# A change to a kernel

A Trainium2 kernel in raw Bass. Each change is traced through the code before it is run; then its result is given, and at the end why.

## The inputs

The reference program's inputs, by name, type and shape:

~~~text
x: float32 [16, 256, 256]
ctx_512: float32 [16, 256, 128]
L0_attn_Wq: float32 [256, 256]
L0_attn_Wk: float32 [256, 256]
L0_attn_Wv: float32 [256, 256]
L0_attn_lambda_params: float32 [4]
L0_attn_g1: float32 [256]
L0_attn_g2: float32 [16]
L0_attn_g3: float32 [256]
L0_attn_W1: float32 [256, 256]
L0_attn_W2: float32 [256, 256]
L0_xattn_Wq: float32 [256, 256]
L0_xattn_bq: float32 [256]
L0_xattn_Wk: float32 [128, 256]
L0_xattn_bk: float32 [256]
L0_xattn_Wv: float32 [128, 256]
L0_xattn_bv: float32 [256]
L0_ffn_wi: float32 [1024, 256]
L0_ffn_bi: float32 [1024]
L0_ffn_wo: float32 [256, 1024]
L0_ffn_bo: float32 [256]
L0_ffn_lora_A: float32 [8, 16, 256]
L0_ffn_lora_B: float32 [8, 1024, 16]
L0_ffn_gate_w: float32 [8, 256]
L0_ffn_gate_b: float32 [8]
~~~

## The kernel

This version passes the check below. Parts that the changes do not touch are left out, as marked.

~~~python
from contextlib import ExitStack
import numpy as np
import concourse.bass as bass
from concourse import mybir
F32 = mybir.dt.float32
F32R = mybir.dt.float32r
BF16 = mybir.dt.bfloat16
ALU = mybir.AluOpType
ACT = mybir.ActivationFunctionType
AX_X = mybir.AxisListType.X
P = 128
UNITS = 16
T = 256
TT = T // P
D = 256
KD = D // P
H, HD = 16, 16
GT = P // H
GROUPS = T // GT
# ... lines 20 to 27 left out
SLOT_FULL = 16 * (UNITS // 2)
class Unit:
    def __init__(self, pair, offset, least):
        self.pair, self.offset = pair, offset
        self.index = 2 * pair + offset
        self.slot = offset % 2
        self.turn = pair + offset // 2
        self.least = least
    def has(self, back):
        return self.least >= back
    def before(self, back):
        return Unit(self.pair, self.offset - back, self.least - back)
def nth(u, per_unit, k, loops=0):
    return u.index * per_unit + (k + loops * UNITS * per_unit)
def landed(u, dmas=1, loops=0):
    return u.turn * (16 * dmas) + 16 * dmas + loops * SLOT_FULL * dmas
def over_units(eng, units, stages):
    last = max(lag for lag, _ in stages)
    deepest = 4 if last <= 2 else 6
    assert last + 2 <= deepest and units % 2 == 0
    def step(t, pair=None):
        for lag, emit in stages:
            if pair is not None:
                emit(Unit(pair, t - lag, deepest - lag))
            elif 0 <= t - lag < units:
                emit(Unit(0, t - lag, t - lag))
    for t in range(deepest):
        step(t)
    with eng.Fori(deepest // 2, units // 2) as pair:
        for t in range(2):
            step(t, pair)
    for t in range(units, units + last):
        step(t)
def decoder(nc, x, ctx_512, Wq, Wk, Wv, lam, g1, g2, g3, W1, W2,
            xWq, xbq, xWk, xbk, xWv, xbv, wi, bi, wo, bo, lora_A, lora_B, gate_w, gate_b, out):
    assert x.shape == (UNITS, T, D)
    with ExitStack() as ctx:
        names = set()
        def sb(name, shape, dt=F32, where=ctx):
            return where.enter_context(nc.sbuf_tensor(name, shape, dt))
        def sem(name):
            assert name not in names
            names.add(name)
            return ctx.enter_context(nc.semaphore(name))
        bank = [ctx.enter_context(nc.psum_tensor(f"bank{i}", [P, 512], F32)) for i in range(8)]
# ... lines 73 to 82 left out
        lbT = pair("lbT", [P, FF])
        gwT = pair("gwT", [P, KD, P])
        identf = sb("identf", [P, P])
        identb = sb("identb", [P, P], BF16)
        g1c = sb("g1c", [P, KD])
# ... lines 88 to 94 stand in the diff
        bqbk = sb("bqbk", [P, 1])
        bqk = sb("bqk", [P, 1])
        qfac = sb("qfac", [P, 1])
        slotmask = sb("slotmask", [P, GT])
        tril = sb("tril", [P, EX, EX])
        mhalf = sb("mhalf", [P, GROUPS])
        qkv_d = nc.dram_tensor("qkv_scratch", (3, UNITS, T, D), F32).ap()
        w_d = nc.dram_tensor("attn_scratch", (UNITS, T, D), F32).ap()
        x1_d = nc.dram_tensor("x1_scratch", (UNITS, T, D), F32).ap()
        x2_d = nc.dram_tensor("x2_scratch", (UNITS, T, D), F32).ap()
# ... lines 105 to 107 left out
        with ExitStack() as a:
            n_in = sb("n_in", [P, 2, D], F32, a)
            nat = {"q": n_in}
            for key in ("k", "v", "w1", "w2", "xq"):
                nat[key] = sb("n_" + key, [P, 2, D], F32, a)
# ... lines 113 to 124 left out
            g2raw = sb("g2raw", [P, H, HD], F32, a)
# ... lines 126 to 131 left out
        s_w = {k: sem("w_" + k) for k in ("early", "late", "small")}
# ... lines 133 to 151 left out
        with ExitStack() as a:
            xin = sb("xin", [P, 2, TT, D], F32, a)
            a_st = sb("a_st", [P, 2, TT, 6], F32, a)
            a_mv = sb("a_mv", [P, 2, TT, 2], F32, a)
            a_ve = sb("a_ve", [P, 2, TT], F32, a)
# ... lines 157 to 163 stand in the diff
        a_qk, a_v, a_negd, a_expd = sem("a_qk"), sem("a_v"), sem("a_negd"), sem("a_expd")
        a_elud, a_fin, a_vcopy = sem("a_elud"), sem("a_fin"), sem("a_vcopy")
        with ExitStack() as a:
            h_k = sb("h_k", [P, 2, 512], F32, a)
            h_v = sb("h_v", [P, 2, 512], F32, a)
            h_q = sb("h_q", [P, 2, 512], F32, a)
# ... lines 170 to 185 stand in the diff
            m_x = sb("m_x", [P, 2, TT, D], F32, a)
            m_sq = sb("m_sq", [P, TT, D], F32, a)
            m_ss = sb("m_ss", [P, TT * H], F32, a)
            m_ms = sb("m_ms", [P, TT * H], F32, a)
            m_rh = sb("m_rh", [P, TT * H], F32, a)
# ... lines 191 to 235 left out
        c_cturned, c_chi, c_clo = sem("c_cturned"), sem("c_chi"), sem("c_clo")
        c_cnhi, c_cnlo = sem("c_cnhi"), sem("c_cnlo")
        c_u, c_uhi, c_ulo = sem("c_u"), sem("c_uhi"), sem("c_ulo")
        c_s, c_mxd, c_mrd, c_nbd, c_pd, c_invd = sem("c_s"), sem("c_mxd"), sem("c_mrd"), sem("c_nbd"), sem("c_pd"), sem("c_invd")
        c_pturned, c_phi, c_plo = sem("c_pturned"), sem("c_phi"), sem("c_plo")
# ... lines 241 to 246 stand in the diff
            f_ve = sb("f_ve", [P, 2, TT], F32, a)
            f_rs = sb("f_rs", [P, 2, TT], F32, a)
            f_xn = sb("f_xn", [P, 2, TT, D], F32, a)
            f_xT = [pair(f"f_xT{i}", [P, KD, T], a) for i in range(2)]
            f_lT = sb("f_lT", [P, T], F32, a)
# ... lines 252 to 271 left out
            f_h1 = sb("f_h1", [P, 2, 512], F32, a)
            f_h2 = sb("f_h2", [P, 2, 512], F32, a)
            f_hs = sb("f_hs", [P, 2, 512], F32, a)
            f_hT = [pair(f"f_hT{i}", [P, FT, T], a) for i in range(2)]
            f_y = sb("f_y", [P, 2, TT, D], F32, a)
# ... lines 277 to 283 stand in the diff
        def blocks(key, rows, k):
            return [nat[key][:, m, k * P:(k + 1) * P] for m in rows]
        jobs = []
        for k in range(KD):
            jobs.append((blocks("q", (0, 1), k) + blocks("k", (0, 1), k), wqkvT, (k, 0, 512), k))
        for k in range(KD):
            jobs.append((blocks("v", (0, 1), k), wqkvT, (k, 512, 768), k))
        for key, dst in (("w1", w1T), ("w2", w2T)):
            jobs.append((blocks(key, (0, 1), 0) + blocks(key, (0, 1), 1), dst, None, None))
# ... lines 293 to 296 left out
        for j in range(0, FT, 2):
            jobs.append((blocks("wo", (0, 1), j) + blocks("wo", (0, 1), j + 1), woT, ("rows", j), None))
# ... lines 299 to 303 left out
        def target(part, at):
            if at is None:
                return part[:, :, :].rearrange("p a b -> p (a b)")
            if at[0] == "rows":
                return part[:, at[1]:at[1] + 2, :].rearrange("p a b -> p (a b)")
# ... lines 309 to 321 stand in the diff
            loads = [(nat["q"][:, m, :], Wq.rearrange("(h e) f -> e h f", e=HD)[8 * m:8 * m + 8]) for m in range(2)]
            loads += [(nat[k], w.rearrange("(m p) f -> p m f", p=P)) for k, w in
                      (("k", Wk), ("v", Wv), ("w1", W1), ("w2", W2), ("xq", xWq), ("xk", xWk), ("xv", xWv))]
            for dst, src in loads:
                sp.dma_start(dst if len(dst.shape) < 3 else dst[:, :, :], src).then_inc(s_w["early"], 16)
            small = [(g1c[:, :], g1.rearrange("(k p) -> p k", p=P)),
# ... lines 328 to 334 stand in the diff
                     (bqc[:, :], xbq.rearrange("(k p) -> p k", p=P)),
                     (bkc[:, :], xbk.rearrange("(k p) -> p k", p=P))]
            for dst, src in small:
                sp.dma_start(dst, src, allow_slow_non_contiguous=True).then_inc(s_w["small"], 16)
            sp.wait_ge(s_gclear, 1)
# ... lines 340 to 344 left out
            for dst, src in late:
                sp.dma_start(dst, src).then_inc(s_w["late"], 16)
            assert (len(loads), len(small), len(late)) == (N_EARLY, N_SMALL, N_LATE)
            sp.wait_ge(s_foldlo, 3)
            sp.wait_ge(s_wlo, len(jobs))
            def load_x(u):
                if u.has(2):
                    sp.wait_ge(ln_norm, nth(u, 1, -1, 0))
                apart(sp)
                sp.dma_start(xin[:, u.slot], x_t[u.index]).then_inc(ln_in[u.slot], 16)
            def store_qkv(u):
                sp.wait_ge(a_fin, nth(u, 2 * 3, 6))
                sp.wait_ge(a_vcopy, nth(u, 1, 1))
                for s in range(3):
                    sp.dma_start(tiles(qkv_d[s])[u.index],
                                 a_out[:, u.slot, :, s * D:(s + 1) * D]).then_inc(a_stored[u.slot], 16)
            over_units(sp, UNITS, [(0, load_x), (2, store_qkv)])
            for i in range(2):
                sp.wait_ge(a_stored[i], 3 * SLOT_FULL)
            def regroup(u, s):
                return qkv_d[s, u.index].rearrange("(g t) (h e) -> t h g e", t=GT, e=HD)
            def load_kv(u):
                if u.has(2):
                    sp.wait_ge(h_part["k"][3], nth(u, 1, -1))
                    sp.wait_ge(h_part["v"][3], nth(u, 1, -1))
                apart(sp)
                for dst, s, landing in ((h_k, 1, h_kin), (h_v, 2, h_vin)):
                    sp.dma_start(dst[:, u.slot].rearrange("p (g e) -> p g e", e=HD), regroup(u, s)).then_inc(landing[u.slot], 16)
            def load_q(u):
                if u.has(2):
                    sp.wait_ge(h_part["q"][3], nth(u, 1, -1))
                apart(sp)
                sp.dma_start(h_q[:, u.slot].rearrange("p (g e) -> p g e", e=HD), regroup(u, 0)).then_inc(h_qin[u.slot], 16)
            def store_w(u):
                sp.wait_ge(h_wd, nth(u, 1, 1))
# ... lines 380 to 386 stand in the diff
                if u.has(2):
                    sp.wait_ge(m_n1d, nth(u, 1, -1))
                    sp.wait_ge(m_xad, nth(u, 1, -1))
                apart(sp)
                sp.dma_start(m_w[:, u.slot], tiles(w_d)[u.index]).then_inc(m_in[u.slot], 16)
                sp.dma_start(m_x[:, u.slot], x_t[u.index]).then_inc(m_in[u.slot], 16)
            def store_x1(u):
                sp.wait_ge(m_yd, nth(u, 1, 1))
                apart(sp)
                sp.dma_start(x1_t[u.index], m_y[:, u.slot]).then_inc(stored[u.slot], 16)
            over_units(sp, UNITS, [(0, load_w), (2, store_x1)])
            for i in range(2):
                sp.wait_ge(stored[i], 2 * SLOT_FULL)
            def load_xc(u):
                if u.has(2):
                    sp.wait_ge(c_xbd, nth(u, 1, -1))
                    apart(sp)
                    sp.wait_ge(ln_norm, nth(u, 1, -1, 1))
                    apart(sp)
                    sp.wait_ge(c_cnlo, nth(u, 1, -1))
                    apart(sp)
                    sp.wait_ge(c_cturned, nth(u, 1, -1))
                apart(sp)
                sp.dma_start(c_x[:, u.slot], x1_t[u.index]).then_inc(ln_in[u.slot], 16)
                sp.dma_start(c_c[:, u.slot], ctx_t[u.index]).then_inc(c_cin[u.slot], 16)
            def store_x2(u):
                sp.wait_ge(c_yd, nth(u, 2, 2))
                apart(sp)
                sp.dma_start(x2_t[u.index], c_y[:, u.slot]).then_inc(stored[u.slot], 16)
# ... lines 416 to 421 stand in the diff
                    apart(sp)
                    sp.wait_ge(f_xbd, nth(u, 1, -1))
                apart(sp)
                sp.dma_start(f_x[:, u.slot], x2_t[u.index]).then_inc(ln_in[u.slot], 16)
            def store_out(u):
                sp.wait_ge(f_yd, nth(u, 2, 2))
                apart(sp)
                sp.dma_start(out_t[u.index], f_y[:, u.slot]).then_inc(stored[u.slot], 16)
            over_units(sp, UNITS, [(0, load_x2), (4, store_out)])
            for i in range(2):
                sp.wait_ge(stored[i], 4 * SLOT_FULL)
        def product(pe, acc, left, right, first=True, last=True, skip=False):
            for n, (a, b) in enumerate(((1, 0), (0, 1), (0, 0))):
# ... lines 435 to 438 left out
        def _(pe):
            pe.wait_ge(s_const, 1)
            pe.wait_ge(s_w["early"], 16 * N_EARLY)
            for n, (blks, _, _, _) in enumerate(jobs):
                if n == EARLY:
                    pe.wait_ge(s_w["late"], 16 * N_LATE)
                if n >= 4:
                    pe.wait_ge(s_stage, n - 3)
                for i, b in enumerate(blks):
# ... lines 448 to 471 left out
            def turn(dst, tile):
                for k in range(KD):
                    for i in range(TT):
                        ins = pe.transpose(dst[:, k * T + i * P:k * T + (i + 1) * P],
# ... lines 476 to 501 left out
            over_units(pe, UNITS, [(2, project), (1, turn_x)])
            pe.wait_ge(a_elud, 2 * UNITS)
            pe.wait_ge(a_vcopy, UNITS)
            PAIRS = [(2, 0), (0, 2), (1, 1), (1, 0), (0, 1), (0, 0)]
            def grouped(acc, wide, parts):
# ... lines 507 to 529 stand in the diff
                if u.has(2):
                    pe.wait_ge(m_lo, nth(u, 1, -1))
                turn(bank[u.slot], m_a2[:, u.slot]).then_inc(m_turned, 1)
            def hidden(u):
                pe.wait_ge(m_lo, nth(u, 1, 1))
# ... lines 535 to 552 left out
            over_units(pe, UNITS, [(2, hidden), (1, turn_attn), (2, mixed)])
            pe.wait_ge(m_yd, UNITS)
            def turn_cx(u):
                pe.wait_ge(c_cin[u.slot], landed(u))
# ... lines 557 to 605 left out
            over_units(pe, UNITS, [(2, scores), (1, turn_cx), (2, turn_p), (2, value), (1, queries), (2, crossed)])
            pe.wait_ge(c_yd, 2 * UNITS)
# ... lines 608 to 612 left out
            def adapters_in(u):
# ... lines 614 to 617 left out
                for n, w in enumerate((gwT, laT)):
# ... lines 619 to 682 left out
            over_units(pe, UNITS, [(2, adapters_in), (3, hidden_a), (2, turn_logits), (4, fed(0)),
                                   (3, hidden_b), (2, turn_masks), (1, turn_f), (4, fed(1))])
        @block.scalar
        def _(act):
            act.wait_ge(s_w["small"], 16 * N_SMALL)
            for n, (blks, _, _, k) in enumerate(jobs):
# ... lines 689 to 692 left out
                act.activation(stage[:, n % 2, 0:width], bank[n % 4][:, 0:width], ACT.Copy,
                               scale=g1c[:, k:k + 1] if k is not None else 1.0).then_inc(s_stage, 1)
            act.wait_ge(s_fold, 1)
            act.activation(flat(xqT[:, :, :]), bank[4][:, :], ACT.Copy).then_inc(s_foldc, 1)
            act.activation(flat(xkT[:, :, :]), bank[5][:, 0:2 * C], ACT.Copy).then_inc(s_foldc, 1)
            act.wait_ge(s_lam, 1)
            act.activation(lexp[:, :], lprod[:, :], ACT.Exp).then_inc(s_lamexp, 1)
            act.wait_ge(s_foldm, 1)
            act.activation(flat(mT[0][:, :, :]), bank[6][:, 0:2 * C], ACT.Copy).then_inc(s_folde, 1)
            act.activation(wbkrow[:, :], bank[7][:, 0:D], ACT.Copy).then_inc(s_folde, 1)
            act.activation(bqbk[:, :], bank[7][:, D:D + 1], ACT.Copy).then_inc(s_folde, 1)
            act.activation(bqk[:, :], bank[7][:, D + 8:D + 9], ACT.Copy).then_inc(s_folde, 1)
            act.activation(xwv[0][:, :], nat["xv"][:, 0, :], ACT.Copy).then_inc(s_folde, 1)
            act.wait_ge(s_foldlo, 3)
            act.wait_ge(s_wlo, len(jobs))
            def a_split(u):
                act.wait_ge(ln_turned, nth(u, 1, 1, 0))
                if u.has(2):
                    act.wait_ge(a_v, nth(u, 1, -1))
                act.activation(flat(a_xT[u.slot][0][:, :, :]), bank[4 * u.slot][:, :], ACT.Copy).then_inc(ln_hi, 1)
            def a_exps(u):
# ... lines 714 to 724 stand in the diff
                act.activation(a_out[:, u.slot, :, 2 * D:3 * D],
                               bank[4 * u.slot + 3][:, :].rearrange("p (i d) -> p i d", i=TT),
                               ACT.Copy).then_inc(a_vcopy, 1)
            over_units(act, UNITS, [(2, a_exps), (1, a_split)])
# ... lines 729 to 767 stand in the diff
                act.wait_ge(m_in[u.slot], landed(u, 2))
                if u.has(1):
                    act.wait_ge(m_ssd, nth(u, 1, 0))
                act.activation(flat(m_sq[:, :, :]), flat(m_w[:, u.slot]), ACT.Square).then_inc(m_sqd, 1)
            def m_squares3(u):
# ... lines 773 to 778 left out
            def m_split(u):
# ... lines 780 to 782 left out
                act.activation(flat(m_aT[u.slot][0][:, :, :]), bank[u.slot][:, :], ACT.Copy).then_inc(m_hi, 1)
# ... lines 784 to 788 left out
            over_units(act, UNITS, [(1, m_squares), (2, m_gelus), (1, m_squares3), (1, m_split)])
            for i in range(2):
                act.wait_ge(stored[i], 2 * SLOT_FULL)
            def c_context(u):
# ... lines 793 to 795 left out
                act.activation(c_cT[u.slot][0][:, :], bank[1][:, 0:T], ACT.Copy).then_inc(c_chi, 1)
            def c_split(u):
# ... lines 798 to 800 left out
                act.activation(flat(c_xT[u.slot][0][:, :, :]), bank[0][:, :], ACT.Copy).then_inc(ln_hi, 1)
            def c_exps(u):
# ... lines 803 to 806 left out
                for i in range(TT):
                    act.activation(c_p[:, i], bank[3][:, i * T:(i + 1) * T], ACT.Exp, bias=c_nb[:, i:i + 1],
                                   accum_out=c_sum[:, i:i + 1]).then_inc(c_pd, 1)
            def c_psplit(u):
# ... lines 811 to 813 left out
                act.activation(flat(c_pT[0][:, :, :]), bank[4][:, :], ACT.Copy).then_inc(c_phi, 1)
            def c_osplit(u):
# ... lines 816 to 818 left out
                act.activation(c_oT[0][:, :], bank[5][:, 0:T], ACT.Copy).then_inc(c_ohi, 1)
            over_units(act, UNITS, [(1, c_context), (2, c_exps), (1, c_split), (2, c_psplit), (2, c_osplit)])
            for i in range(2):
                act.wait_ge(stored[i], 3 * SLOT_FULL)
            def f_split(u):
# ... lines 824 to 826 left out
                act.activation(flat(f_xT[u.slot][0][:, :, :]), bank[0][:, :], ACT.Copy).then_inc(ln_hi, 1)
            def f_adapters(u):
# ... lines 829 to 831 left out
                act.activation(f_lT[:, :], bank[1][:, 0:T], ACT.Copy).then_inc(f_lTd, 1)
                if u.has(2):
                    act.wait_ge(f_adm, nth(u, 3, -3))
                act.activation(f_a[:, u.slot], bank[1][:, T:2 * T], ACT.Copy).then_inc(f_ad_, 1)
            def f_exps(u):
# ... lines 837 to 839 left out
                act.activation(flat(f_ex[:, :, :]), flat(f_sh[:, :, :]), ACT.Exp).then_inc(f_exd, 1)
            def relus(u, j, ready, out_slot, done, back):
                act.wait_ge(ready, nth(u, 4, j + 1))
                if j >= 2 or u.has(1):
                    act.wait_ge(f_hsd, nth(u, 4, j - 1))
                for c in range(2):
                    f = 2 * j + c
                    ins = act.activation(out_slot[:, j % 2, c * T:(c + 1) * T], bank[4 + j][:, c * T:(c + 1) * T],
                                         ACT.Relu, bias=bic[:, f:f + 1])
                ins.then_inc(done, 1)
# ... lines 850 to 859 left out
            over_units(act, UNITS, [(2, f_adapters), (3, relus_a), (2, f_exps), (3, relus_b), (1, f_split)])
        @block.vector
        def _(dve):
# ... lines 863 to 865 left out
            dve.wait_ge(s_w["small"], 16 * N_SMALL)
            dve.tensor_tensor(lprod[:, :], lamt[:, 0:4:2], lamt[:, 1:4:2], ALU.mult).then_inc(s_lam, 1)
            dve.wait_ge(s_small, 1)
            for k in range(2):
                ins = dve.tensor_scalar(bkwide[:, k, :], onesw[:, :], bkc[:, k:k + 1], None, ALU.mult)
            ins.then_inc(s_small, 1)
            for h in range(H):
                dve.tensor_scalar(g2row[:, h, :], g2raw[:, 0, :], 1.0 - LAMBDA_INIT, None, ALU.mult)
            for n, (blks, dst, at, k) in enumerate(jobs):
                width = len(blks) * P
                dve.wait_ge(s_stage, n + 1)
                dve.tensor_copy(target(dst[0], at), stage[:, n % 2, 0:width]).then_inc(s_whi, 1)
                if n % 2:
                    dve.wait_ge(s_whi, n + 1)
                    dve.wait_ge(s_wlo, n)
                    dve.tensor_tensor(target(dst[1], at), stage[:, n % 2, 0:width],
                                      target(dst[0], at).bitcast(F32), ALU.subtract).then_inc(s_wlo, 1)
            dve.wait_ge(s_lamexp, 1)
            dve.tensor_tensor(ldiff[:, :], lexp[:, 1:2], lexp[:, 0:1], ALU.subtract).then_inc(s_lam, 1)
            dve.wait_ge(s_lam, 2)
            dve.tensor_scalar(qfac[:, :], ldiff[:, :], LAMBDA_INIT, HEAD_SCALE, ALU.subtract, ALU.mult).then_inc(s_foldlo, 1)
            dve.wait_ge(s_folde, 5)
            dve.tensor_tensor(flat(mT[1][:, :, :]), bank[6][:, 0:2 * C], flat(mT[0][:, :, :]).bitcast(F32),
                              ALU.subtract).then_inc(s_foldlo, 1)
            dve.tensor_tensor(xwv[1][:, :], nat["xv"][:, 0, :], xwv[0][:, :].bitcast(F32), ALU.subtract).then_inc(s_foldlo, 1)
            dve.wait_ge(s_foldlo, 3)
            dve.wait_ge(s_wlo, len(jobs))
            def moments(u, loops, src, st, mv):
                dve.wait_ge(ln_in[u.slot], landed(u, 1, loops))
                for i in range(TT):
                    ins = dve.bn_stats(st[:, u.slot, i, :], src[:, u.slot, i, :])
                ins.then_inc(ln_stats, 1)
                dve.wait_ge(ln_stats, nth(u, 1, 1, loops))
                apart(dve)
# ... lines 900 to 902 left out
            def normalise(u, loops, src, mv, rs, dst):
                dve.wait_ge(ln_rstd, nth(u, 1, 1, loops))
                for i in range(TT):
                    ins = dve.tensor_scalar(dst[:, u.slot, i, :], src[:, u.slot, i, :], mv[:, u.slot, i, 0:1],
                                            rs[:, u.slot, i:i + 1], ALU.subtract, ALU.mult)
                ins.then_inc(ln_norm, 1)
            def low(u, hi_done, hi, lo, src, done, loops=0):
                dve.wait_ge(hi_done, nth(u, 1, 1, loops))
                dve.tensor_tensor(lo, src, hi.bitcast(F32), ALU.subtract).then_inc(done, 1)
# ... lines 912 to 920 left out
            def a_elus(u):
                for i in range(TT):
                    dve.wait_ge(a_expd, nth(u, 2, i + 1))
                    if u.has(1):
                        dve.wait_ge(a_fin, nth(u, 6, 3 * i - 3))
                    dve.scalar_tensor_tensor(out=a_elu[:, i], in0=bank[4 * u.slot + 1 + i][:, :], scalar=0.0,
                                             in1=a_exp[:, i], op0=ALU.max, op1=ALU.add).then_inc(a_elud, 1)
            over_units(dve, UNITS, [(1, a_moments), (2, a_elus), (1, a_normalise), (1, a_low)])
            for i in range(2):
                dve.wait_ge(a_stored[i], 3 * SLOT_FULL)
            def rest(u, key, src, dst, r):
                dve.wait_ge(h_part[key][0], nth(u, 1, 1))
                if u.has(1):
                    dve.wait_ge(h_part[key][3], nth(u, 1, 0))
                dve.tensor_tensor(h_r[:, r], src, dst[:, 0], ALU.subtract).then_inc(h_part[key][1], 1)
# ... lines 936 to 967 stand in the diff
                dve.wait_ge(m_sqd, nth(u, 1, 1))
                if u.has(1):
                    dve.wait_ge(m_msd, nth(u, 1, 0))
                dve.tensor_reduce(m_ss[:, :], m_sq[:, :, :].rearrange("p i (h e) -> p (i h) e", e=HD),
                                  AX_X, ALU.add).then_inc(m_ssd, 1)
            def m_heads(u):
                dve.wait_ge(m_rhd, nth(u, 1, 1))
                wide = m_rh[:, :].rearrange("p (n o) -> p n o", o=1).broadcast_to([P, TT * H, HD])
                dve.tensor_tensor(m_n1[:, :, :].rearrange("p i (h e) -> p (i h) e", e=HD),
                                  m_w[:, u.slot].rearrange("p i (h e) -> p (i h) e", e=HD), wide, ALU.mult).then_inc(m_n1d, 1)
# ... lines 978 to 980 left out
                for i in range(TT):
                    ins = dve.tensor_tensor(m_at[:, i], m_n1[:, i], g2row[:, :, :].rearrange("p h e -> p (h e)"), ALU.mult)
                ins.then_inc(m_atd, 1)
            def m_third(u):
                dve.wait_ge(m_r3d, nth(u, 1, 1))
                dve.wait_ge(m_s3d, nth(u, 2, 2))
                for i in range(TT):
                    ins = dve.scalar_tensor_tensor(out=m_t3[:, i], in0=m_at[:, i], scalar=m_r3[:, i:i + 1],
                                                   in1=g3row[:, :], op0=ALU.mult, op1=ALU.mult)
# ... lines 990 to 992 left out
            def m_gsplit(u):
# ... lines 994 to 999 left out
                dve.tensor_tensor(lo, m_g[:, u.slot], hi.bitcast(F32), ALU.subtract).then_inc(m_glo, 1)
# ... lines 1001 to 1006 left out
            over_units(dve, UNITS, [(1, m_sums), (2, m_gsplit), (1, m_heads), (1, m_third), (1, m_low), (2, m_residual)])
# ... lines 1008 to 1023 left out
            def c_usplit(u):
# ... lines 1025 to 1029 left out
                dve.scalar_tensor_tensor(out=c_uT[u.slot][1][:, :], in0=bank[2][:, 0:T], scalar=bqk[:, 0:1],
                                         in1=c_uT[u.slot][0][:, :].bitcast(F32), op0=ALU.add,
                                         op1=ALU.subtract).then_inc(c_ulo, 1)
            def c_max(u):
# ... lines 1034 to 1042 left out
                dve.scalar_tensor_tensor(out=c_nb[:, :], in0=c_r[:, u.slot], scalar=bqbk[:, 0:1], in1=c_mr[:, :],
                                         op0=ALU.add, op1=ALU.subtract).then_inc(c_nbd, 1)
# ... lines 1045 to 1050 left out
            def c_residual(u):
# ... lines 1052 to 1056 left out
                for i in range(TT):
                    dve.scalar_tensor_tensor(out=c_y[:, u.slot, i], in0=bank[6 + u.slot][:, i * D:(i + 1) * D],
                                             scalar=c_inv[:, i:i + 1], in1=c_xb[:, u.slot, i],
                                             op0=ALU.mult, op1=ALU.add).then_inc(c_yd, 1)
            over_units(dve, UNITS, [(1, c_moments), (2, c_max), (1, c_clow), (1, c_normalise), (2, c_plow),
# ... lines 1062 to 1076 left out
                ins.then_inc(chain["sem"], 1)
                dve.wait_ge(chain["sem"], nth(u, LINKS, chain["n"]))
            def f_shift(u):
                chain["n"] = 0
                dve.wait_ge(f_lturned, nth(u, 1, 1))
                link(u, dve.tensor_tensor(f_lg[:, :, :], bank[1][:, 0:TT * P].rearrange("p (i e) -> p i e", i=TT)[:, :, 0:EX],
                                          gbrow[:, :].rearrange("p (o e) -> p o e", o=1).broadcast_to([P, TT, EX]), ALU.add))
                link(u, dve.tensor_reduce(f_mx[:, :], f_lg[:, :, :], AX_X, ALU.max))
                dve.tensor_tensor(f_sh[:, :, :], f_lg[:, :, :],
                                  f_mx[:, :].rearrange("p (i o) -> p i o", o=1).broadcast_to([P, TT, EX]),
                                  ALU.subtract).then_inc(f_top1, 1)
            def f_rank(u):
# ... lines 1089 to 1091 left out
                ins = dve.tensor_tensor(f_sc[:, :, :], f_ex[:, :, :],
                                        f_iv[:, :].rearrange("p (i o) -> p i o", o=1).broadcast_to([P, TT, EX]), ALU.mult)
                link(u, ins)
                for i in range(TT):
                    mine = f_sc[:, i, :].rearrange("p (e o) -> p e o", o=1).broadcast_to([P, EX, EX])
                    other = f_sc[:, i, :].rearrange("p (o j) -> p o j", o=1).broadcast_to([P, EX, EX])
# ... lines 1098 to 1100 left out
                for i in range(TT):
                    ins = dve.tensor_tensor(f_eq[:, i], f_eq[:, i], tril[:, :, :], ALU.mult)
# ... lines 1103 to 1110 left out
                for m in range(2):
                    for i in range(TT):
                        ins = dve.tensor_scalar(f_m[:, m, i],
                                                f_rk[:, i, :].rearrange("p (e o) -> p e o", o=1).broadcast_to([P, EX, R]),
                                                float(m), None, ALU.is_equal)
                    ins.then_inc(f_md, 1)
                link(u, dve.scalar_tensor_tensor(out=flat(f_top[:, :, :]), in0=flat(f_rk[:, :, :]), scalar=1.5,
                                                 in1=flat(f_sc[:, :, :]), op0=ALU.is_lt, op1=ALU.mult))
# ... lines 1119 to 1121 left out
                if u.has(1):
                    dve.wait_ge(f_bod, nth(u, 1, 0))
                link(u, dve.tensor_scalar(f_vs2[:, :], f_vs[:, u.slot], 2.0, None, ALU.mult))
                assert chain["n"] == LINKS
                dve.memset(f_iv[:, 0:1], 0.0).then_inc(f_top2, 1)
            def f_masked(u):
# ... lines 1128 to 1131 left out
                for m in range(2):
                    dve.tensor_tensor(f_ad[:, m], f_a[:, u.slot], bank[2][:, m * T:(m + 1) * T], ALU.mult).then_inc(f_adm, 1)
                dve.wait_ge(f_adm, nth(u, 3, 2))
                dve.tensor_tensor(f_ad[:, 1], f_ad[:, 1], f_ad[:, 0], ALU.subtract).then_inc(f_adm, 1)
# ... lines 1136 to 1141 left out
                dve.tensor_tensor(lo, flat(f_ad[:, :, :]), hi.bitcast(F32), ALU.subtract).then_inc(f_adlo, 1)
            def hidden_split(j):
                def emit(u):
# ... lines 1145 to 1150 left out
                    dve.tensor_tensor(lo, f_hs[:, j % 2], hi.bitcast(F32), ALU.subtract).then_inc(f_hlo, 1)
# ... lines 1152 to 1156 left out
            def f_residual(i):
                def emit(u):
                    dve.wait_ge(f_vkd, nth(u, 1, 1))
                    dve.wait_ge(f_o, nth(u, 2, i + 1))
                    if i == 0:
                        dve.wait_ge(f_xbd, nth(u, 1, 1))
                        if u.has(2):
                            dve.wait_ge(stored[u.slot], u.turn * 16 + 3 * SLOT_FULL)
                    dve.scalar_tensor_tensor(out=f_y[:, u.slot, i], in0=bank[3][:, i * D:(i + 1) * D],
                                             scalar=f_vk[:, u.slot, i:i + 1], in1=f_xb[:, u.slot, i],
                                             op0=ALU.mult, op1=ALU.add).then_inc(f_yd, 1)
                return emit
            over_units(dve, UNITS, [(1, f_moments), (3, f_keep), (2, f_shift), (3, hidden_split(0)), (1, f_normalise),
# ... lines 1170 to 1173 left out
        def _(pool):
            pool.memset(identf[:, :], 0.0).then_inc(s_cleared, 1)
            pool.memset(tril[:, :, :], 1.0).then_inc(s_cleared, 1)
            pool.memset(slotmask[:, :], 1.0).then_inc(s_cleared, 1)
# ... lines 1178 to 1182 left out
            pool.affine_select(out=slotmask[:, :], in_=slotmask[:, :], compare_op=ALU.is_ge, fill=0.0, base=0,
                               pattern=[[-H, GT]], channel_multiplier=1).then_inc(s_cleared, 1)
            pool.wait_ge(s_cleared, 4)
            pool.affine_select(out=slotmask[:, :], in_=slotmask[:, :], compare_op=ALU.is_gt, fill=0.0, base=H,
                               pattern=[[H, GT]], channel_multiplier=-1)
            pool.wait_ge(s_const, 1)
            pool.tensor_copy(identb[:, :], identf[:, :])
            for n, (blks, dst, at, k) in enumerate(jobs):
                if n % 2 == 0:
# ... lines 1192 to 1195 left out
                    pool.tensor_tensor(target(dst[1], at), stage[:, n % 2, 0:width],
                                       target(dst[0], at).bitcast(F32), ALU.subtract).then_inc(s_wlo, 1)
            pool.wait_ge(s_foldlo, 3)
            pool.wait_ge(s_wlo, len(jobs))
            def rstd(u, step_sem, ready, src, scale, add, tmp, out_ap, width, done, loops=0):
                pool.wait_ge(*ready)
                apart(pool)
                pool.tensor_scalar(tmp, src, scale, add, ALU.mult, ALU.add).then_inc(step_sem, 1)
                pool.wait_ge(step_sem, nth(u, 1, 1, loops))
                pool.tensor_tensor(out_ap, tmp, mhalf[:, 0:width], ALU.pow).then_inc(done, 1)
            def a_rstds(u):
# ... lines 1207 to 1210 left out
            def a_final(u):
                for i in range(TT):
                    pool.wait_ge(a_elud, nth(u, 2, i + 1))
                    if i == 0 and u.has(2):
                        pool.wait_ge(a_stored[u.slot], u.turn * 48)
                    apart(pool)
# ... lines 1217 to 1238 stand in the diff
                if u.has(1):
                    pool.wait_ge(m_n1d, nth(u, 1, 0))
                rstd(u, m_msd, (m_ssd, nth(u, 1, 1)), m_ss[:, :], 1.0 / HD, RMS_EPS, m_ms[:, :], m_rh[:, :], TT * H, m_rhd)
            def m_rthird(u):
                if u.has(1):
# ... lines 1244 to 1254 left out
            over_units(pool, UNITS, [(1, m_rheads), (1, m_rthird), (1, m_sum)])
# ... lines 1256 to 1262 left out
            def c_natural(u):
                pool.wait_ge(c_cin[u.slot], landed(u))
# ... lines 1265 to 1267 left out
                apart(pool)
                pool.tensor_scalar(hi, flat(c_c[:, u.slot]), 1.0, 0.0, ALU.mult, ALU.add).then_inc(c_cnhi, 1)
                pool.wait_ge(c_cnhi, nth(u, 1, 1))
                pool.tensor_tensor(lo, flat(c_c[:, u.slot]), hi.bitcast(F32), ALU.subtract).then_inc(c_cnlo, 1)
            def c_products(u):
# ... lines 1273 to 1275 left out
                for i in range(TT):
                    ins = pool.tensor_tensor(c_rr[:, i], c_xn[:, u.slot, i], wbkrow[:, :], ALU.mult)
# ... lines 1278 to 1280 left out
                pool.wait_ge(ln_in[u.slot], landed(u, 1, 1))
# ... lines 1282 to 1284 left out
            over_units(pool, UNITS, [(1, c_rstds), (1, c_natural), (1, c_products)])
# ... lines 1286 to 1300 left out
            def f_bias(u):
                pool.wait_ge(f_top2, nth(u, 1, 1))
                apart(pool)
                for i in range(TT):
                    ins = pool.tensor_scalar(f_bo[:, i], borow[:, :], f_vs2[:, i:i + 1], 0.0, ALU.mult, ALU.add)
                ins.then_inc(f_bod, 1)
                pool.wait_ge(f_bod, nth(u, 1, 1))
                pool.wait_ge(ln_in[u.slot], landed(u, 1, 2))
# ... lines 1309 to 1314 stand in the diff
        "L0_attn_g2", "L0_attn_g3", "L0_attn_W1", "L0_attn_W2", "L0_xattn_Wq", "L0_xattn_bq", "L0_xattn_Wk",
        "L0_xattn_bk", "L0_xattn_Wv", "L0_xattn_bv", "L0_ffn_wi", "L0_ffn_bi", "L0_ffn_wo", "L0_ffn_bo",
        "L0_ffn_lora_A", "L0_ffn_lora_B", "L0_ffn_gate_w", "L0_ffn_gate_b"]
def kernel(**inputs):
    import numpy as _np
# ... lines 1320 to 1332 left out
~~~

## The check

Each version is built for the chip and then run in the instruction-level simulator with its race detector on. The run must end, and the outputs must be finite and agree with the reference within bounds. A version can fail by a data race, a semaphore race, a deadlock, NaN or inf, wrong values, a read of memory that it has not written, or a refusal by the build. The simulator fills memory that was never written with NaN and refuses most reads of bytes that still belong to an earlier tile.

## Change 1, to the kernel above

~~~diff
--- before.py
+++ after.py
@@ -88,7 +88,6 @@
         g2row = sb("g2row", [P, H, HD])
         g3row = sb("g3row", [P, D])
         bvrow = sb("bvrow", [P, D])
-        borow = sb("borow", [P, D])
         gbrow = sb("gbrow", [P, EX])
         bic = sb("bic", [P, FT])
         wbkrow = sb("wbkrow", [P, D])
@@ -157,7 +156,6 @@
             a_rs = sb("a_rs", [P, 2, TT], F32, a)
             a_xn = sb("a_xn", [P, 2, TT, D], F32, a)
             a_xT = [pair(f"a_xT{i}", [P, KD, T], a) for i in range(2)]
-            a_neg = sb("a_neg", [P, 2, 512], F32, a)
             a_exp = sb("a_exp", [P, 2, 512], F32, a)
             a_elu = sb("a_elu", [P, 2, 512], F32, a)
             a_out = sb("a_out", [P, 2, TT, 3 * D], F32, a)
@@ -170,16 +168,18 @@
             h_kp = sb("h_kp", [P, 3, 512], BF16, a)
             h_qp = sb("h_qp", [P, 3, 512], BF16, a)
             h_vp = sb("h_vp", [P, 2, 3, 512], BF16, a)
-            h_mp = sb("h_mp", [P, 3, 512], BF16, a)
-            h_r = sb("h_r", [P, 4, 512], F32, a)
-            h_kd = sb("h_kd", [P, 2, 3, GROUPS, GT, HD], BF16, a)
-            h_qd = sb("h_qd", [P, 2, 3, GROUPS, GT, HD], BF16, a)
+            h_mp = sb("h_mp", [P, 2, 3, 512], BF16, a)
+            h_r = sb("h_r", [P, 3, 512], F32, a)
             h_w = sb("h_w", [P, 512], F32, a)
+            h_wide = sb("h_wide", [P, 2, 2, 3, GT, 512], BF16, a)
+            h_kd, h_qd = h_wide[:, 0], h_wide[:, 1]
         h_kin = [sem(f"h_kin{i}") for i in range(2)]
         h_vin = [sem(f"h_vin{i}") for i in range(2)]
         h_qin = [sem(f"h_qin{i}") for i in range(2)]
         h_part = {k: [sem(f"h_{k}_{s}") for s in ("p1", "rest", "p2", "p3")] for k in "kvqm"}
-        h_kdd, h_qdd = sem("h_kdd"), sem("h_qdd")
+        h_zeroed = sem("h_zeroed")
+        h_kdd = [sem(f"h_kdd{i}") for i in range(2)]
+        h_qdd = [sem(f"h_qdd{i}") for i in range(2)]
         h_kv, h_out, h_wd = sem("h_kv"), sem("h_out"), sem("h_wd")
         with ExitStack() as a:
             m_w = sb("m_w", [P, 2, TT, D], F32, a)
@@ -241,6 +241,7 @@
         c_o, c_ohi, c_olo = sem("c_o"), sem("c_ohi"), sem("c_olo")
         c_f, c_yd = sem("c_f"), sem("c_yd")
         with ExitStack() as a:
+            borow = sb("borow", [P, D], F32, a)
             f_x = sb("f_x", [P, 2, TT, D], F32, a)
             f_st = sb("f_st", [P, 2, TT, 6], F32, a)
             f_mv = sb("f_mv", [P, 2, TT, 2], F32, a)
@@ -277,7 +278,7 @@
         f_la, f_lTd, f_ad_, f_lturned = sem("f_la"), sem("f_lTd"), sem("f_acopied"), sem("f_lturned")
         f_top1, f_exd, f_top2, f_vsd, f_md = sem("f_top1"), sem("f_exd"), sem("f_top2"), sem("f_vsd"), sem("f_md")
         f_mT, f_adm, f_adhi, f_adlo = sem("f_mT"), sem("f_adm"), sem("f_adhi"), sem("f_adlo")
-        f_bod, f_vs2d, f_xbd = sem("f_bod"), sem("f_vs2d"), sem("f_xbd")
+        f_bod, f_xbd = sem("f_bod"), sem("f_xbd")
         f_base, f_more = sem("f_base"), sem("f_more")
         f_h1d, f_h2d, f_hsd, f_hhi, f_hlo = sem("f_h1d"), sem("f_h2d"), sem("f_hsd"), sem("f_hhi"), sem("f_hlo")
         f_vkd, f_o, f_yd = sem("f_vkd"), sem("f_o"), sem("f_yd")
@@ -309,13 +310,17 @@
             if at[0] == "flat":
                 return part[:, at[1]:at[1] + 512]
             return part[:, at[0], at[1]:at[2]]
-        N_EARLY, N_SMALL, N_LATE = 9, 10, 12
+        N_EARLY, N_SMALL, N_LATE = 9, 9, 12
         f_chain = sem("f_chain")
         s_passed = sem("waits_passed")
         def apart(eng):
             eng.sem_inc(s_passed, 1)
         def flat(ap):
             return ap.rearrange("p a b -> p (a b)")
+        def by_e(ap):
+            return ap.rearrange("p (g e) -> p e g", e=HD)
+        def in_e(ap):
+            return ap.rearrange("p (e g) -> p e g", e=HD)
         block = ctx.enter_context(nc.Block())
         @block.sync
         def _(sp):
@@ -328,7 +333,6 @@
                      (lamt[:, :], lam.rearrange("(a n) -> a n", a=1).broadcast_to([P, 4])),
                      (g3row[:, :], g3.rearrange("(a n) -> a n", a=1).broadcast_to([P, D])),
                      (bvrow[:, :], xbv.rearrange("(a n) -> a n", a=1).broadcast_to([P, D])),
-                     (borow[:, :], bo.rearrange("(a n) -> a n", a=1).broadcast_to([P, D])),
                      (gbrow[:, :], gate_b.rearrange("(a n) -> a n", a=1).broadcast_to([P, EX])),
                      (g2raw[:, 0, :], g2.rearrange("(a n) -> a n", a=1).broadcast_to([P, HD])),
                      (bic[:, :], bi.rearrange("(k p) -> p k", p=P)),
@@ -380,7 +384,24 @@
                 apart(sp)
                 sp.dma_start(w_d[u.index].rearrange("(g t) (h e) -> t h g e", t=GT, e=HD),
                              h_w[:, :].rearrange("p (g e) -> p g e", e=HD)).then_inc(stored[u.slot], 16)
-            over_units(sp, UNITS, [(0, load_kv), (1, load_q), (3, store_w)])
+            def spread(u, wide, parts, landing):
+                for t in range(GT):
+                    rows = slice(t * H, (t + 1) * H)
+                    sp.dma_start(wide[rows, u.slot, :, t, :], parts[rows]).then_inc(landing[u.slot], 16)
+            def spread_k(u):
+                sp.wait_ge(h_part["k"][3], nth(u, 1, 1))
+                if u.has(2):
+                    sp.wait_ge(h_kv, nth(u, 1, -1))
+                apart(sp)
+                spread(u, h_kd, h_kp, h_kdd)
+            def spread_q(u):
+                sp.wait_ge(h_part["q"][3], nth(u, 1, 1))
+                if u.has(2):
+                    sp.wait_ge(h_out, nth(u, 1, -1))
+                apart(sp)
+                spread(u, h_qd, h_qp, h_qdd)
+            sp.wait_ge(h_zeroed, UNITS)
+            over_units(sp, UNITS, [(0, load_kv), (0, load_q), (2, spread_q), (1, spread_k), (4, store_w)])
             for i in range(2):
                 sp.wait_ge(stored[i], 1 * SLOT_FULL)
             def load_w(u):
@@ -416,6 +437,7 @@
             over_units(sp, UNITS, [(0, load_xc), (2, store_x2)])
             for i in range(2):
                 sp.wait_ge(stored[i], 3 * SLOT_FULL)
+            sp.dma_start(borow[:, :], bo.rearrange("(a n) -> a n", a=1).broadcast_to([P, D])).then_inc(s_w["small"], 16)
             def load_x2(u):
                 if u.has(2):
                     sp.wait_ge(ln_norm, nth(u, 1, -1, 2))
@@ -507,23 +529,23 @@
                 for g in range(GROUPS):
                     for n, (a, b) in enumerate(PAIRS):
                         ins = pe.matmul(acc[:, g * HD:(g + 1) * HD],
-                                        wide[:, a, g].rearrange("p t e -> p (t e)"),
+                                        wide[:, a].rearrange("p t c -> p (t c)")[:, g:GT * 512:GROUPS],
                                         parts[:, b, g * HD:(g + 1) * HD],
                                         start=n == 0, stop=n == len(PAIRS) - 1)
                 return ins
             def heads_kv(u):
-                pe.wait_ge(h_kdd, nth(u, 3, 3))
+                pe.wait_ge(h_kdd[u.slot], landed(u, GT))
                 pe.wait_ge(h_part["v"][3], nth(u, 1, 1))
                 if u.has(2):
                     pe.wait_ge(h_part["m"][1], nth(u, 1, -1))
                 grouped(bank[u.slot], h_kd[:, u.slot], h_vp[:, u.slot]).then_inc(h_kv, 1)
             def heads_out(u):
-                pe.wait_ge(h_qdd, nth(u, 3, 3))
+                pe.wait_ge(h_qdd[u.slot], landed(u, GT))
                 pe.wait_ge(h_part["m"][3], nth(u, 1, 1))
                 if u.has(2):
                     pe.wait_ge(h_wd, nth(u, 1, -1))
-                grouped(bank[2 + u.slot], h_qd[:, u.slot], h_mp).then_inc(h_out, 1)
-            over_units(pe, UNITS, [(3, heads_out), (2, heads_kv)])
+                grouped(bank[2 + u.slot], h_qd[:, u.slot], h_mp[:, u.slot]).then_inc(h_out, 1)
+            over_units(pe, UNITS, [(2, heads_kv), (3, heads_out)])
             pe.wait_ge(h_wd, UNITS)
             def turn_attn(u):
                 pe.wait_ge(m_a2d, nth(u, 1, 1))
@@ -714,11 +736,11 @@
                 for i in range(TT):
                     b = bank[4 * u.slot + 1 + i]
                     act.wait_ge(a_qk, nth(u, 2, i + 1))
-                    act.activation(a_neg[:, i], b[:, :], ACT.Relu, scale=-1.0).then_inc(a_negd, 1)
-                    act.wait_ge(a_negd, nth(u, 2, i + 1))
                     if u.has(1):
                         act.wait_ge(a_elud, nth(u, 2, i - 1))
-                    act.activation(a_exp[:, i], a_neg[:, i], ACT.Exp, scale=-1.0).then_inc(a_expd, 1)
+                    act.activation(a_exp[:, i], b[:, :], ACT.Relu, scale=-1.0).then_inc(a_negd, 1)
+                    act.wait_ge(a_negd, nth(u, 2, i + 1))
+                    act.activation(a_exp[:, i], a_exp[:, i], ACT.Exp, scale=-1.0).then_inc(a_expd, 1)
                 act.wait_ge(a_v, nth(u, 1, 1))
                 if u.has(2):
                     act.wait_ge(a_stored[u.slot], u.turn * 48)
@@ -729,39 +751,39 @@
             for i in range(2):
                 act.wait_ge(a_stored[i], 3 * SLOT_FULL)
             def part1(key, dst, src):
-                act.activation(dst[:, 0], src, ACT.Copy).then_inc(h_part[key][0], 1)
+                act.activation(dst, src, ACT.Copy).then_inc(h_part[key][0], 1)
             def part2(u, key, dst, r):
                 act.wait_ge(h_part[key][1], nth(u, 1, 1))
                 act.activation(dst[:, 1], h_r[:, r], ACT.Copy).then_inc(h_part[key][2], 1)
             def kv_parts(u):
                 act.wait_ge(h_kin[u.slot], landed(u))
                 if u.has(1):
-                    act.wait_ge(h_kdd, nth(u, 3, 0))
-                part1("k", h_kp, h_k[:, u.slot])
+                    act.wait_ge(h_kdd[u.before(1).slot], landed(u.before(1), GT))
+                part1("k", in_e(h_kp[:, 0]), by_e(h_k[:, u.slot]))
                 act.wait_ge(h_vin[u.slot], landed(u))
                 if u.has(2):
                     act.wait_ge(h_kv, nth(u, 1, -1))
-                part1("v", h_vp[:, u.slot], h_v[:, u.slot])
+                part1("v", h_vp[:, u.slot, 0], h_v[:, u.slot])
                 part2(u, "k", h_kp, 0)
                 part2(u, "v", h_vp[:, u.slot], 1)
             def q_parts(u):
                 act.wait_ge(h_qin[u.slot], landed(u))
                 if u.has(1):
-                    act.wait_ge(h_qdd, nth(u, 3, 0))
-                part1("q", h_qp, h_q[:, u.slot])
-                part2(u, "q", h_qp, 2)
+                    act.wait_ge(h_qdd[u.before(1).slot], landed(u.before(1), GT))
+                part1("q", in_e(h_qp[:, 0]), by_e(h_q[:, u.slot]))
+                part2(u, "q", h_qp, 0)
             def m_parts(u):
                 act.wait_ge(h_kv, nth(u, 1, 1))
-                if u.has(1):
-                    act.wait_ge(h_out, nth(u, 1, 0))
-                part1("m", h_mp, bank[u.slot][:, :])
-                part2(u, "m", h_mp, 3)
+                if u.has(2):
+                    act.wait_ge(h_out, nth(u, 1, -1))
+                part1("m", h_mp[:, u.slot, 0], bank[u.slot][:, :])
+                part2(u, "m", h_mp[:, u.slot], 2)
             def w_copy(u):
                 act.wait_ge(h_out, nth(u, 1, 1))
                 if u.has(1):
                     act.wait_ge(stored[u.before(1).slot], landed(u.before(1)))
                 act.activation(h_w[:, :], bank[2 + u.slot][:, :], ACT.Copy).then_inc(h_wd, 1)
-            over_units(act, UNITS, [(1, kv_parts), (2, q_parts), (3, w_copy), (2, m_parts)])
+            over_units(act, UNITS, [(4, w_copy), (1, kv_parts), (1, q_parts), (2, m_parts)])
             for i in range(2):
                 act.wait_ge(stored[i], 1 * SLOT_FULL)
             def m_squares(u):
@@ -936,32 +958,16 @@
             def part3(u, key, dst, r):
                 dve.wait_ge(h_part[key][2], nth(u, 1, 1))
                 dve.tensor_tensor(dst[:, 2], h_r[:, r], dst[:, 1], ALU.subtract).then_inc(h_part[key][3], 1)
-            def spread(u, key, wide, src, done):
-                for part, ready in enumerate((0, 2, 3)):
-                    dve.wait_ge(h_part[key][ready], nth(u, 1, 1))
-                    for t in range(GT):
-                        ins = dve.tensor_scalar(wide[:, part, :, t, :],
-                                                src[:, part].rearrange("p (g e) -> p g e", e=HD),
-                                                slotmask[:, t:t + 1], None, ALU.mult)
-                    ins.then_inc(done, 1)
-            def spread_k(u):
-                if u.has(2):
-                    dve.wait_ge(h_kv, nth(u, 1, -1))
-                spread(u, "k", h_kd[:, u.slot], h_kp, h_kdd)
-            def spread_q(u):
-                if u.has(2):
-                    dve.wait_ge(h_out, nth(u, 1, -1))
-                spread(u, "q", h_qd[:, u.slot], h_qp, h_qdd)
             def k_part3(u):
                 part3(u, "k", h_kp, 0)
             def q_part3(u):
-                part3(u, "q", h_qp, 2)
+                part3(u, "q", h_qp, 0)
             def m_rest(u):
                 dve.wait_ge(h_kv, nth(u, 1, 1))
-                rest(u, "m", bank[u.slot][:, :], h_mp, 3)
+                rest(u, "m", bank[u.slot][:, :], h_mp[:, u.slot], 2)
             def m_part3(u):
-                part3(u, "m", h_mp, 3)
-            over_units(dve, UNITS, [(2, q_part3), (2, spread_q), (2, m_rest), (1, k_part3), (2, m_part3), (1, spread_k)])
+                part3(u, "m", h_mp[:, u.slot], 2)
+            over_units(dve, UNITS, [(1, k_part3), (1, q_part3), (2, m_rest), (2, m_part3)])
             for i in range(2):
                 dve.wait_ge(stored[i], 1 * SLOT_FULL)
             def m_sums(u):
@@ -1217,22 +1223,29 @@
                     for lo, hi, fac in ((0, P, HEAD_SCALE), (P, D, qfac[:, 0:1]), (D, 2 * D, 1.0)):
                         pool.tensor_scalar(a_out[:, u.slot, i, lo:hi], a_elu[:, i, lo:hi], -1.0, fac,
                                            ALU.add, ALU.mult).then_inc(a_fin, 1)
-            over_units(pool, UNITS, [(1, a_rstds), (2, a_final)])
+            ZEROS = 2 * 3 * GT * 512 // UNITS
+            wide_flat = h_wide[:, :, :, :, :, :].rearrange("p a s n t c -> p (a s n t c)").bitcast(F32)
+            def h_zero(u):
+                apart(pool)
+                pool.memset(wide_flat[:, bass.ds(u.index * ZEROS, ZEROS)], 0.0).then_inc(h_zeroed, 1)
+            over_units(pool, UNITS, [(1, a_rstds), (2, a_final), (2, h_zero)])
             for i in range(2):
                 pool.wait_ge(a_stored[i], 3 * SLOT_FULL)
             def rest(u, key, src, dst, r):
                 pool.wait_ge(h_part[key][0], nth(u, 1, 1))
-                if u.has(1):
-                    pool.wait_ge(h_part[key][3], nth(u, 1, 0))
-                pool.tensor_tensor(h_r[:, r], src, dst[:, 0], ALU.subtract).then_inc(h_part[key][1], 1)
+                if key == "q":
+                    pool.wait_ge(h_part["k"][3], nth(u, 1, 1))
+                elif u.has(1):
+                    pool.wait_ge(h_part["q" if key == "k" else "v"][3], nth(u, 1, 0))
+                pool.tensor_tensor(r, src, dst, ALU.subtract).then_inc(h_part[key][1], 1)
             def h_rests(u):
-                rest(u, "k", h_k[:, u.slot], h_kp, 0)
-                rest(u, "v", h_v[:, u.slot], h_vp[:, u.slot], 1)
+                rest(u, "k", by_e(h_k[:, u.slot]), in_e(h_kp[:, 0]), in_e(h_r[:, 0]))
+                rest(u, "v", h_v[:, u.slot], h_vp[:, u.slot, 0], h_r[:, 1])
                 pool.wait_ge(h_part["v"][2], nth(u, 1, 1))
                 pool.tensor_tensor(h_vp[:, u.slot, 2], h_r[:, 1], h_vp[:, u.slot, 1], ALU.subtract).then_inc(h_part["v"][3], 1)
             def h_qrest(u):
-                rest(u, "q", h_q[:, u.slot], h_qp, 2)
-            over_units(pool, UNITS, [(1, h_rests), (2, h_qrest)])
+                rest(u, "q", by_e(h_q[:, u.slot]), in_e(h_qp[:, 0]), in_e(h_r[:, 0]))
+            over_units(pool, UNITS, [(1, h_rests), (1, h_qrest)])
             for i in range(2):
                 pool.wait_ge(stored[i], 1 * SLOT_FULL)
             def m_rheads(u):
@@ -1309,6 +1322,7 @@
                 if u.has(2):
                     pool.wait_ge(f_yd, nth(u, 2, -2))
                 pool.tensor_tensor(flat(f_xb[:, u.slot]), flat(f_bo[:, :, :]), flat(f_x[:, u.slot]), ALU.add).then_inc(f_xbd, 1)
+            pool.wait_ge(s_w["small"], 16 * (N_SMALL + 1))
             over_units(pool, UNITS, [(1, f_rstds), (3, f_sums(0)), (3, f_sums(1)), (3, f_sums(2)), (3, f_sums(3)),
                                      (2, f_bias)])
 _INS = ["x", "ctx_512", "L0_attn_Wq", "L0_attn_Wk", "L0_attn_Wv", "L0_attn_lambda_params", "L0_attn_g1",
~~~

### Trace

1. The hunks, in order.
 - `borow` leaves the persistent set.
 - `a_neg` goes.
 - `h_mp` gets two slots and `h_r` three rows. `h_wide` replaces the two wide buffers. `h_kdd` and `h_qdd` become per-slot pairs, and `h_zeroed` is new.
 - `borow` reappears first in the f scope, and `f_vs2d` is gone.
 - `N_SMALL` is 9, and `by_e`/`in_e` are added.
 - SP spreads by DMA, waits on `h_zeroed`, has new lags, and loads `borow` late.
 - PE reads with stride 32 and its stages are reordered.
 - ACT does Relu and Exp in `a_exp`; its part stages have new operands and lags.
 - DVE loses its spreads.
 - Pool gains `h_zero`, shares `h_r[:, 0]` between k and q, and waits for `borow`.

2. Small loads. The list is now g1c, lamt, g3row, bvrow, gbrow, g2raw, bic, bqc, bkc: nine, as the assert wants. The early waits are for 144. Can the tenth DMA on `s_w["small"]` help meet them? It is issued after `sp.wait_ge(stored[i], 3 * SLOT_FULL)`, whose stores depend on ACT and DVE work behind those waits. Pool then waits for 16 * 10 = 160 before the loop holding `f_bias`, the printed reader. The write lands on a c buffer's bytes after every c store, and those stores depend on the c results. Closed.

3. In-place exp. Relu writes `a_exp[:, i]` after `act.wait_ge(a_elud, nth(u, 2, i - 1))`. For unit 1, i = 0 this is 1, the elu of unit 0, i = 0, which read the same half. Exp waits for `a_negd` before reading what Relu wrote, so the same-engine dependency has its semaphore. That elu needs only the earlier `a_expd`, so there is no cycle.

4. `h_zero` writes phase H memory while phase A runs. Do those bytes hold live A data? Bytes per partition in A:
 - xin 4096, st 96, mv 32, ve 16, rs 16: 4256.
 - a_xn 4096, giving 8352.
 - a_xT: two pairs of 2048-byte halves, 8192, giving 16544.
 - a_exp and a_elu 8192, giving 24736; a_out 12288, giving 37024.

 H ahead of `h_wide`: h_k, h_v, h_q 12288; h_kp and h_qp 6144; h_vp 6144; h_mp 6144; h_r 6144; h_w 2048. That is 38912. Both scopes open at the same stack level, so `h_wide` starts past the A buffers. With `a_neg` kept the A buffers would have summed to 41120. Setup buffers there are finished: Pool passed `s_foldlo` 3 and every `s_wlo`, and `h_zero` follows `a_final`.

5. Coverage. `h_wide` has 2*2*3*8*512 = 49152 bf16 elements, or 24576 as F32. `ZEROS` is 24576 // 16 = 1536, so unit 0 clears 0..1535, unit 7 clears 10752..12287 and unit 15 clears 23040..24575. SP waits for 16 before any spread, and PE sees the zeros through SP's wait and the DMA semaphores. Every spread rewrites only diagonal blocks, so the zeros persist.

6. Space. H is 38912 + 98304 = 137216 bytes. The Trainium skill gives about 208 KiB usable, leaving 75776 bytes for persistent buffers. Many of those (lines 73 to 82) are left out, so the total cannot be formed. Moving `borow` saves 1024 bytes at this peak. This remains a risk.

7. Layout. Partition is t*16+h. The DMA puts rows 16t..16t+15 into `wide[rows, slot, :, t, :]`, shape [16, 3, 512] on both sides, with partitions only in dim 0. The column is e*32+g through `in_e`. PE slices `[:, g:GT * 512:GROUPS]`: element t*512+e*32+g, 4096/32 = 128 columns in order t*16+e, as the old `(t e)`. For g = 31 the last is 4095, in bounds. `h_r[:, 0]` is e-major too, so the flat second and third parts agree. v and m remain g-major, as the moving slice requires.

8. Landing counts. `landed(u, 8)` is turn*128+128: 128 for units 0 and 1, 512 for unit 6, 1024 for unit 15. All eight DMAs of a unit share a semaphore. Can unit u+2's increments fill unit u's count? `spread_k(u+2)` waits for `h_kv` of u, and `spread_q(u+2)` for `h_out` of u; PE issued those after the full count. Partial counts are never used.

9. Buffer reuse.
 - ACT rewrites `h_kp` only after the previous unit's full `h_kdd`, and `h_qp` after `h_qdd`. The spread waited for part 3, hence for Pool's rest too.
 - `h_r[:, 0]`: Pool's k rest waits for q part 3 of u-1, and the q rest for k part 3 of u. Row 1 waits for v part 3, row 2 for m part 3.
 - `h_mp[:, slot]`: ACT waits for `h_out` of u-2, and DVE's third part follows ACT's second.
 - Bank[slot] is rewritten after m rest of u-2, itself after ACT's part 1. Bank[2+slot] waits for `h_wd` of u-2.

10. Deadlock, at middle trip t = 8.
 - SP: load 8, spread_q 6, spread_k 7, store 4.
 - ACT: w_copy 4, kv 7, q 7, m 6.
 - PE: kv 6, out 5. DVE: k 7, q 7, m 6. Pool: k, v, q 7.
 - w_copy 4 needs h_out 4, from PE's trip 7, and the store of 3, from SP's trip 7.
 - kv_parts 7 needs `h_kdd` of 6 and h_kv 5, both from trip 7. Pool's k rest 7 needs q part 3 of 6, also earlier.
 - q_parts 7 needs `h_qdd` of 6 in this trip. SP issues spread_q 6 before it blocks in spread_k 7, and spread_q 6 needs q part 3 of 6 and h_out 4.
 - q rest 7 waits for DVE's k part 3, which stands first on DVE.
 - m_parts 6 needs h_kv 6, which needs `h_kdd` of 6 and v part 3 of 6.

 No cycle.

11. Ends. At t = 0 only loads run; at t = 1, spread_k 0, kv and q parts 0. Lag 4 picks depth 6, so the loop starts at pair 3 with least 2 for store_w and w_copy, index 2 at its first emit. The drain on SP and ACT runs t = 16..19, w_copy 15 and store 15 at 19. PE's heads_out 15 falls at t = 18 and spread_q 15 at t = 17. All 16 units are served.

12. Operand legality. Pool's new operands are SBUF with three dims; the m rest, which reads PSUM, remains on DVE. PE's stationary operand has one free step of 32. The DMAs do not cast: bf16 to bf16. The memset output is a contiguous F32 view. `f_vs2d` appears on no printed line; omitted lines cannot be judged.

13. No fault is established. The riskiest access is the early memset of `h_wide`, closed by 38912 being above 37024, with SP's `h_zeroed` wait covering the spreads. The q spread ordering closes through SP's stage order. What remains is the unformable space total, where a refusal would come first. The forecast is a pass.

Verdict before the run: it passes the check (chance of passing: 80 in 100).

### Result

The version passed the check.

## Why change 1 passed

A near version failed with a data race:

~~~text
RaceCondition: Single-core race (core 0)
WRITE(a_out) without proper synchronization with prior op WRITE(h_wide) which is Pool instruction #33, but this WRITE is only synchronized with Pool instructions through #26.
Prior Instruction I-9127 :  PL Memset out=[dt.float32@h_wide_set:[[24576, 128], [1, 1536]]] mode=Const constant=0  update:S[h_zeroed]++1
Current Instruction I-6479 : ACT Activation wait:S[a_v]>=2 out=[dt.float32@a_out_set+2048:[[3072, 128], [768, 2], [1, 256]]] in=[dt.float32@bank7_set:[[512, 128], [1, 512]], 0, 1, 0] func=ActivationFunctionType.Copy  update:S[a_vcopy]++1
~~~

From that version to this one:

~~~diff
--- before.py
+++ after.py
@@ -157,5 +157,4 @@
             a_xn = sb("a_xn", [P, 2, TT, D], F32, a)
             a_xT = [pair(f"a_xT{i}", [P, KD, T], a) for i in range(2)]
-            a_neg = sb("a_neg", [P, 2, 512], F32, a)
             a_exp = sb("a_exp", [P, 2, 512], F32, a)
             a_elu = sb("a_elu", [P, 2, 512], F32, a)
@@ -738,9 +737,9 @@
                     b = bank[4 * u.slot + 1 + i]
                     act.wait_ge(a_qk, nth(u, 2, i + 1))
-                    act.activation(a_neg[:, i], b[:, :], ACT.Relu, scale=-1.0).then_inc(a_negd, 1)
-                    act.wait_ge(a_negd, nth(u, 2, i + 1))
                     if u.has(1):
                         act.wait_ge(a_elud, nth(u, 2, i - 1))
-                    act.activation(a_exp[:, i], a_neg[:, i], ACT.Exp, scale=-1.0).then_inc(a_expd, 1)
+                    act.activation(a_exp[:, i], b[:, :], ACT.Relu, scale=-1.0).then_inc(a_negd, 1)
+                    act.wait_ge(a_negd, nth(u, 2, i + 1))
+                    act.activation(a_exp[:, i], a_exp[:, i], ACT.Exp, scale=-1.0).then_inc(a_expd, 1)
                 act.wait_ge(a_v, nth(u, 1, 1))
                 if u.has(2):
@@ -1225,9 +1224,9 @@
                         pool.tensor_scalar(a_out[:, u.slot, i, lo:hi], a_elu[:, i, lo:hi], -1.0, fac,
                                            ALU.add, ALU.mult).then_inc(a_fin, 1)
-            ZEROS = 2 * 2 * 3 * GT * 512 // UNITS
-            wide_flat = h_wide[:, :, :, :, :, :].rearrange("p a s n t c -> p (a s n t c)")
+            ZEROS = 2 * 3 * GT * 512 // UNITS
+            wide_flat = h_wide[:, :, :, :, :, :].rearrange("p a s n t c -> p (a s n t c)").bitcast(F32)
             def h_zero(u):
                 apart(pool)
-                pool.memset(wide_flat[:, bass.ds(u.index * ZEROS, ZEROS)].bitcast(F32), 0.0).then_inc(h_zeroed, 1)
+                pool.memset(wide_flat[:, bass.ds(u.index * ZEROS, ZEROS)], 0.0).then_inc(h_zeroed, 1)
             over_units(pool, UNITS, [(1, a_rstds), (2, a_final), (2, h_zero)])
             for i in range(2):
~~~

The riskiest access is `h_zero`'s memset, which writes phase H memory while phase A still runs. No wait orders it against ACT's next `a_out` copy. Only placement keeps it safe. The A buffers sum to 37024 bytes per partition, and the H buffers ahead of `h_wide` sum to 38912, so over 1,800 bytes separate them.

The near version kept `a_neg`, another 4096 bytes. `a_out` then spans about 28,850 to 41,150, and `h_wide` still starts at 38912. The message fits. Element offset 2048 is slot 1, columns from 512, and its i = 1 block covers bytes from about 40,100 to about 41,150. The first memset clears 1536 F32 elements, bytes 38912 to 45056. ACT had synchronised with Pool only through #26, while the memset is #33.

Removing `a_neg` and running Relu and Exp inside `a_exp` takes the overlap away. The in-place form stays ordered because the `a_elud` wait now precedes Relu and the `a_negd` wait precedes Exp.

The deciding rule comes from the message: overlapping writes on two engines need a semaphore chain between them. The addresses are summed from the printed shapes, with both scopes starting at one level. The chip was not run.

The trace in hindsight. The forecast was right. Step 4 decided it: 37024 against 38912, and it also foresaw 41120 with `a_neg` kept, the near version's fault. Step 12 is false in "`f_vs2d` appears on no printed line": it stands on the removed declaration. The sums of the buffer sizes recount correctly. Step 6 left the space total open because persistent buffers are left out; the pass settles that the build fits. Step 12's doubt about omitted uses of `f_vs2d` is settled too, since the build succeeded. Step 4's claim that setup buffers are finished rests partly on left-out readers, and the simulator pass found no race there.

To carry over. When a change clears a later phase's buffer early, add up both scopes' bytes from their common start, and check that the buffer begins past every earlier-phase buffer whose accesses no semaphore orders with the clear.
